# A change to a kernel

A Trainium2 kernel in Tile. Each change is traced through the code before it is run; then its result is given, and at the end why.

## The inputs

From the reference program:

~~~python
kernel_name = 'mk_adaln_d2_jaxref_r8_9d8ab7'
~~~

The reference program's inputs, by name, type and shape:

~~~text
L0_attn_x: float32 [8, 512, 128]
L0_attn_ln1_w: float32 [128]
L0_attn_ln1_b: float32 [128]
L0_attn_ln2_w: float32 [128]
L0_attn_ln2_b: float32 [128]
L0_attn_q_w: float32 [128, 128]
L0_attn_q_b: float32 [128]
L0_attn_k_w: float32 [128, 128]
L0_attn_k_b: float32 [128]
L0_attn_v_w: float32 [128, 128]
L0_attn_v_b: float32 [128]
L0_attn_o_w: float32 [128, 128]
L0_attn_o_b: float32 [128]
L0_attn_in_proj_w: float32 [128, 512]
L0_attn_conv_w: float32 [256, 4]
L0_attn_conv_b: float32 [256]
L0_attn_x_proj_w: float32 [256, 40]
L0_attn_dt_w: float32 [8, 256]
L0_attn_dt_b: float32 [256]
L0_attn_A_log: float32 [256, 16]
L0_attn_D_param: float32 [256]
L0_attn_ssm_out_w: float32 [256, 128]
L0_attn_mix_weight: float32 [128]
L0_attn_ffn_w1: float32 [128, 512]
L0_attn_ffn_b1: float32 [512]
L0_attn_ffn_w2: float32 [512, 128]
L0_attn_ffn_b2: float32 [128]
L0_ffn_Wr1: float32 [128, 32]
L0_ffn_br1: float32 [32]
L0_ffn_Wr2: float32 [32, 8]
L0_ffn_br2: float32 [8]
L0_ffn_Ws1: float32 [128, 512]
L0_ffn_bs1: float32 [512]
L0_ffn_Ws2: float32 [512, 128]
L0_ffn_bs2: float32 [128]
L0_ffn_We1: float32 [8, 128, 512]
L0_ffn_be1: float32 [8, 512]
L0_ffn_We2: float32 [8, 512, 128]
L0_ffn_be2: float32 [8, 128]
L0_c: float32 [8, 128]
L0_wmod: float32 [128, 768]
L1_attn_Wq: float32 [128, 128]
L1_attn_bq: float32 [128]
L1_attn_Wk: float32 [128, 128]
L1_attn_bk: float32 [128]
L1_attn_Wv: float32 [128, 128]
L1_attn_bv: float32 [128]
L1_ffn_W_r: float32 [128, 128]
L1_ffn_W_k: float32 [128, 128]
L1_ffn_W_v: float32 [128, 128]
L1_ffn_mu_r: float32 [128]
L1_ffn_mu_k: float32 [128]
L1_c: float32 [8, 128]
L1_wmod: float32 [128, 768]
~~~

## The kernel

This version passes the check below. Parts that the changes do not touch are left out, as marked.

~~~python
from contextlib import ExitStack
from itertools import chain
import concourse.bass as bass
import concourse.tile as tile
from concourse import mybir
from concourse._compat import with_exitstack
F32 = mybir.dt.float32
BF16 = mybir.dt.bfloat16
U32 = mybir.dt.uint32
AF = mybir.ActivationFunctionType
ALU = mybir.AluOpType
AX = mybir.AxisListType
PSUM = bass.MemoryType.PSUM
DRAM = bass.MemoryType.DRAM
P = 128
NB = 8
T = 512
NTT = T // P
C = 128
NH, HD = 16, 8
NG = NH // 4
HV = HD + 1
DI, DS, DC, DR = 256, 16, 4, 8
NDI = DI // P
NE = 8
FF = 512
NFF = FF // P
H1, D1 = 8, 16
PADS = 65 - NB
NEG = -1.0e30
EPS = 1e-5
MIX, REST, SECOND = range(3)
_VEC = [
# ... lines 34 to 38 left out
_WA = [
# ... lines 40 to 42 left out
_WB = [("qkv", 3 * C), ("r", C), ("k", C), ("v", C)]
_ROW = [("v_b", NH * HV), ("br2", NE), ("qkv_b", 3 * C)]
_CONST = [
    ("ident", P), ("centre", P), ("mean", 1), ("den", 4), ("iota", NE),
]
_MASK = [("mask", P), ("maskT", P)]
def _cols(spec):
    at, out = 0, {}
    for name, n in spec:
        out[name] = (at, at + n)
        at += n
    return out, at
VEC, NVEC = _cols(_VEC)
WA, NWA = _cols(_WA)
WB, NWB = _cols(_WB)
ROW, NROW = _cols(_ROW)
CST, NCST = _cols(_CONST)
MSK, NMSK = _cols(_MASK)
class Step(float):
    def __new__(cls, cost, lag=0.0, pe=None):
        self = super().__new__(cls, cost)
        self.lag, self.pe = lag, cost if pe is None else pe
        return self
SOON = 0.06
# ... lines 67 to 84 left out
):
    nc = tc.nc
    const = ctx.enter_context(tc.tile_pool(name="const", bufs=1))
    pmm = ctx.enter_context(tc.tile_pool(name="pmm", bufs=3, space=PSUM))
    dram = ctx.enter_context(tc.tile_pool(name="dram", bufs=2, space=DRAM))
    io = ctx.enter_context(tc.tile_pool(name="io", bufs=1))
    lnp = ctx.enter_context(tc.tile_pool(name="lnp", bufs=1))
    cst_sb = const.tile([P, NCST], F32, name="cst_sb")
    nc.sync.dma_start(out=cst_sb, in_=cst)
    vec_sb = const.tile([P, NVEC], F32, name="vec_sb")
    nc.scalar.dma_start(out=vec_sb, in_=vec)
    wa_sb = const.tile([P, NWA], F32, name="wa_sb")
    nc.scalar.dma_start(out=wa_sb, in_=wa)
    dtw_sb = const.tile([DR, DI], F32, name="dtw_sb")
    nc.gpsimd.dma_start(out=dtw_sb, in_=dtw)
    wr2_sb = const.tile([32, NE], F32, name="wr2_sb")
    nc.gpsimd.dma_start(out=wr2_sb, in_=wr2)
    row_sb = const.tile([P, NROW], F32, name="row_sb")
    nc.gpsimd.dma_start(out=row_sb, in_=row.partition_broadcast(P))
    def cv(name, j=0, n=1):
        a, _ = VEC[name]
        return vec_sb[:, a + j : a + j + n]
    def cw(name):
        a, b = WA[name]
        return wa_sb[:, a:b]
    def cc(name):
        a, b = CST[name]
        return cst_sb[:, a:b]
    def crow(name):
        a, b = ROW[name]
        return row_sb[:, a:b]
# ... lines 116 to 120 left out
    ident_b = const.tile([P, P], BF16, name="ident_b")
    nc.vector.tensor_copy(ident_b, ident)
    masks_b = const.tile([P, NMSK], BF16, name="masks_b")
    mask_b, maskT_b = (masks_b[:, a:b] for a, b in (MSK["mask"], MSK["maskT"]))
    own = const.tile([P, 10 + NG + NDI * DS + NB], F32, name="own")
# ... lines 126 to 128 left out
    omu = own[:, 4:6]
    mhalf = own[:, 6:10]
    nc.gpsimd.memset(mhalf, -0.5)
    xT = const.tile([P, NB, T], F32, name="xT")
    def mm_tile(name):
        return pmm.tile([P, 512], F32, tag="mm", name=name)
    mods = []
    with tc.tile_pool(name="modp", bufs=1) as modp:
        msk_sb = modp.tile([P, NMSK], F32, name="msk_sb")
        nc.gpsimd.dma_start(out=msk_sb, in_=msk)
        nc.vector.tensor_copy(masks_b, msk_sb)
        for l in range(2):
            wm = modp.tile([P, 6, C], F32, name=f"wm{l}")
            nc.sync.dma_start(out=wm, in_=wmod[l].rearrange("p (j c) -> p j c", j=6))
            ct = modp.tile([P, NB], F32, name=f"ct{l}")
            nc.sync.dma_start(out=ct, in_=cT[l])
            st = modp.tile([P, NB], F32, name=f"st{l}")
# ... lines 146 to 151 left out
            md = const.tile([P, 6, NB], F32, name=f"mod{l}")
# ... lines 153 to 155 left out
            for j in (2, 5):
                sg = modp.tile([P, NB], F32, name=f"sg{l}_{j}")
                nc.vector.tensor_scalar(sg, md[:, j, :], 0.0, 2.0, ALU.is_ge, ALU.mult)
                ab = modp.tile([P, NB], F32, name=f"ab{l}_{j}")
# ... lines 160 to 165 left out
    def mod(l, j, b):
        return mods[l][:, j, b : b + 1]
# ... lines 168 to 176 left out
    nc.vector.tensor_scalar(omu[:, 0:1], cv("mu_r"), -1.0, 1.0, ALU.mult, ALU.add)
    nc.vector.tensor_scalar(omu[:, 1:2], cv("mu_k"), -1.0, 1.0, ALU.mult, ALU.add)
    def weave(*parts):
        live = []
        for k, (pieces, whole, begin, end) in enumerate(parts):
            live.append([begin, k, iter(pieces), (end - begin) / whole, 0.0])
        now = 0.0
        while live:
            part = min(live, key=lambda p: (p[0] + SOON * max(0.0, p[4] - now), p[1]))
            cost = next(part[2], None)
            if cost is None:
                live.remove(part)
                continue
            part[0] += cost * part[3]
            now += getattr(cost, "pe", cost)
            part[4] = now + getattr(cost, "lag", 0.0)
    marks = []
    def mark(ins):
        marks[:] = [ins.ins]
    def paced(pieces):
        pieces, cost = iter(pieces), 0.0
        while cost is not None:
            if marks:
                with tc.issue_after(marks[0]):
                    cost = next(pieces, None)
            else:
                cost = next(pieces, None)
            if cost is not None:
                yield cost
    def alone(*parts):
        for _ in chain(*parts):
            pass
    def normalised(src, name, lane, cost=0.9, n=T, ring=mm_tile, wait=0.0):
# ... lines 210 to 213 left out
        sq = lnp.tile([P, T], F32, tag=f"ln_s{lane}", name=f"{name}_s")
        nc.scalar.activation(sq[:, :n], mps, AF.Square)
        d = lnp.tile([P, T], F32, tag=f"ln_d{lane}", name=f"{name}_d")[:, :n]
# ... lines 217 to 220 left out
        for j, (_, lo) in enumerate(blocks):
# ... lines 222 to 228 left out
        sd = lnp.tile([P, NTT], F32, tag=f"ln_r{lane}", name=f"{name}_r")
        nj = len(blocks)
        nc.vector.tensor_scalar(sd[:, :nj], vps[:, :nj], EPS, None, ALU.add)
        nc.gpsimd.tensor_tensor(sd[:, :nj], sd[:, :nj], mhalf[:, :nj], ALU.pow)
        yield Step(cost + wait, 5.0, 0.9)
        rps = ring(f"{name}_rb")
        for j, (k, lo) in enumerate(blocks):
# ... lines 236 to 244 left out
        return d
    def layernorm(dst, src, scale, bias, name, lane, cost=0.9, n=T, ring=mm_tile, wait=0.0):
        d = yield from normalised(src, name, lane, cost, n, ring, wait)
        nc.scalar.activation(dst, d, AF.Identity, bias=bias, scale=scale)
        yield Step(cost, 1.3, 0.0)
    U = T // NB
    NQ = NB // 2
    wb_sb = const.tile([P, NWB], F32, name="wb_sb")
    at2 = []
    def cwb(name):
        lo, hi = WB[name]
        return wb_sb[:, lo:hi]
    def half(k):
        return slice(U * k, U * k + U)
    def attention2(s, at):
        hT = at.tile([P, 2, T], F32, tag="pr", name=f"hT{s}", bufs=2)[:, 0, :]
        yield from layernorm(hT, xT[:, s, :], mod(1, 1, s), mod(1, 0, s), f"lnc{s}", SECOND)
        kv = at.tile([P, NB, 2, C], F32, tag="kv", name=f"kv{s}", bufs=1)
        q = at.tile([P, NQ, C], F32, tag="q2", name=f"q2_{s}", bufs=1)
        bias = crow("qkv_b").unsqueeze(1)
        for i0 in range(0, NB, 2):
            ps = mm_tile(f"kv{s}_{i0}")
            for i in range(2):
                for k in range(2):
                    nc.tensor.matmul(
                        ps[half(k), 2 * C * i : 2 * C * (i + 1)],
                        lhsT=hT[:, (i0 + i) * U : (i0 + i + 1) * U],
                        rhs=cwb("qkv")[:, C:],
                        start=True,
                        stop=True,
                    )
            nc.vector.tensor_add(
                kv[:, i0 : i0 + 2, :, :].rearrange("p i k c -> p i (k c)"),
                ps.rearrange("p (i c) -> p i c", i=2),
                bias[:, :, C:].to_broadcast([P, 2, 2 * C]),
            )
            yield Step(0.9, 0.8)
        ps = mm_tile(f"q2{s}")
        for i in range(NQ):
            for k in range(2):
                nc.tensor.matmul(
                    ps[half(k), C * i : C * (i + 1)],
                    lhsT=hT[:, (NQ * k + i) * U : (NQ * k + i + 1) * U],
                    rhs=cwb("qkv")[:, :C],
                    start=True,
                    stop=True,
                )
        nc.vector.tensor_add(
            q, ps.rearrange("p (i c) -> p i c", i=NQ), bias[:, :, :C].to_broadcast([P, NQ, C])
        )
        yield Step(0.9, 3.0)
        yield from paced(attended(s, at, q, kv))
    def attended(s, at, q, kv):
        sc = at.tile([P, NQ, NB, H1], F32, tag="sc", name=f"sc{s}", bufs=1)
        def summed(last):
            i, pr = last
            nc.vector.tensor_reduce(
                sc[:, i, :, :].rearrange("p j h -> p (j h)"),
                pr.rearrange("p j (h d) -> p (j h) d", d=D1),
                AX.X,
                ALU.add,
            )
        last = None
        for i in range(NQ):
            pr = at.tile([P, NB, C], F32, tag="pr", name=f"pr{s}_{i}", bufs=2)
# ... lines 310 to 317 left out
        scale = float(D1) ** -0.5
        s3 = [P, NQ, NB, H1]
        mx = at.tile([P, NQ, H1], F32, tag="mx", name=f"mx{s}", bufs=1)
# ... lines 321 to 324 left out
        nc.scalar.activation(sc, sc, AF.Exp, scale=scale)
        nc.scalar.activation(mx, mx, AF.Exp, scale=-scale)
        sm = at.tile([P, NQ, H1], F32, tag="sm", name=f"sm{s}", bufs=1)
# ... lines 328 to 333 left out
        ao = at.tile([P, NQ, C], F32, tag="ao", name=f"ao1_{s}", bufs=1)
        def gathered(last):
            i, pr = last
            nc.vector.tensor_reduce(ao[:, i, :], pr.rearrange("p j c -> p c j"), AX.X, ALU.add)
        last = None
        for i in range(NQ):
            pr = at.tile([P, NB, C], F32, tag="pr", name=f"pv{s}_{i}", bufs=2)
# ... lines 341 to 354 left out
        kept = dram.tile([NB, U, C], F32, tag=f"ao{s}", name=f"kept{s}", bufs=1)
# ... lines 356 to 360 left out
    def load_x(b):
        xin = io.tile([P, NTT, C], F32, tag="xio", name=f"xin{b}")
        nc.sync.dma_start(out=xin, in_=x[b].rearrange("(j p) c -> p j c", p=P))
        ps = mm_tile(f"xT{b}")
        for j in range(NTT):
            nc.tensor.transpose(ps[:, j * P : (j + 1) * P], xin[:, j, :], ident)
        nc.scalar.copy(xT[:, b, :], ps)
    with ExitStack() as l0:
        banks = l0.enter_context(ExitStack())
        psc = banks.enter_context(tc.tile_pool(name="psc", bufs=2, space=PSUM))
        pacc = banks.enter_context(tc.tile_pool(name="pacc", bufs=1, space=PSUM))
        act = l0.enter_context(tc.tile_pool(name="act", bufs=1))
        ssm = l0.enter_context(tc.tile_pool(name="ssm", bufs=2))
        wk = l0.enter_context(tc.tile_pool(name="wk", bufs=2))
        a2 = l0.enter_context(tc.tile_pool(name="a2", bufs=2))
        mpad = const.tile([P, NTT, 4, 32], F32, name="mpad")
        nc.gpsimd.memset(mpad, 0.0)
        def quadrant(i):
            return slice(32 * i, 32 * i + 32)
        def attention(b):
            h, xn = ready[b]
            va = act.tile([P, NTT, NH * HV + 32 - HV], F32, tag="va", name=f"va{b}", bufs=2)
# ... lines 383 to 400 left out
            def projections(g):
# ... lines 402 to 405 left out
                qT = act.tile([P, T], F32, tag="qT", name=f"qT{b}_{g}", bufs=2)
# ... lines 407 to 412 left out
                kT = act.tile([P, T], F32, tag="kT", name=f"kT{b}_{g}", bufs=2)
# ... lines 414 to 416 left out
            def products(name, mask, parts):
                tiles = [
                    psc.tile([P, 2, 512], F32, tag="sc", name=f"{name}_{pr}") for pr in range(2)
# ... lines 420 to 438 left out
            STEPS = ((0, 1), (2,), (3,))
            def maxima(g, step, lag=0.0):
                qT, kT = qTs[g], kTs[g]
                parts, c0 = [], 0
                for qi in STEPS[step]:
                    n = (qi + 1) * P
                    parts.append((c0, n, c0 + qi * P, qT[:, qi * P : n], kT[:, :n]))
                    c0 += n
                tiles = products(f"s{b}_{g}_{step}", mask_b, parts)
                for qi, (a, n, _, _, _) in zip(STEPS[step], parts):
                    for pr in range(2):
                        mark(
                            nc.vector.tensor_reduce(
                                mpad[:, qi, 2 * pr : 2 * pr + 2, HD : HD + 1],
                                tiles[pr][:, :, a : a + n],
                                AX.X,
                                ALU.max,
                                negate=True,
                            )
                        )
                yield Step(0.6 + 0.25 * c0 / P, 2.2 + lag)
            def shifts(g):
                ps = mm_tile(f"mT{b}_{g}")
                for qi in range(NTT):
                    nc.tensor.transpose(
                        ps[:, qi * P : (qi + 1) * P],
                        mpad[:, qi, :, :].rearrange("p i d -> p (i d)"),
                        ident,
                    )
                mark(nc.vector.tensor_add(qTs[g], qTs[g], ps))
                avs[g] = pacc.tile([P, T], F32, tag="acc", name=f"av{b}_{g}")
                yield Step(1.2, 3.0, 0.5)
            exs = {}
            def exponentials(g, step, lag):
# ... lines 473 to 481 left out
                for pr in range(2):
                    t = wk.tile([P, 2, T], F32, tag="ex", name=f"ex{b}_{g}_{step}_{pr}")
# ... lines 484 to 487 left out
            def values(g, step):
# ... lines 489 to 502 left out
                if step == len(STEPS) - 1:
                    a = act.tile([P, T], F32, tag="at", name=f"at{b}_{g}", bufs=3)
                    nc.scalar.copy(a, avs.pop(g))
                    sums[g] = a
            def projected(g):
                a = sums.pop(g)
                dps = mm_tile(f"den{b}_{g}")
                for j in range(NTT):
                    nc.tensor.matmul(
                        dps[:, 4 * j : 4 * j + 4],
                        lhsT=a[:, j * P : (j + 1) * P],
                        rhs=den_w,
                        start=True,
                        stop=True,
                    )
                rd = wk.tile([P, NTT * 4], F32, tag="rd", name=f"rd{b}_{g}")
                nc.vector.reciprocal(rd, dps[:, : NTT * 4])
                yield Step(0.9, 2.2)
                rps = mm_tile(f"rb{b}_{g}")
                for j in range(NTT):
                    for i in range(4):
                        nc.tensor.matmul(
                            rps[quadrant(i), j * P : (j + 1) * P],
                            lhsT=rd[:, 4 * j + i : 4 * j + i + 1].to_broadcast([P, 32]),
                            rhs=ident,
                            start=True,
                            stop=True,
                        )
                mark(nc.vector.tensor_mul(a, a, rps))
                yield Step(0.9, 2.2)
                sums[g] = a
                if g % 2 == 0:
                    return
                ps = mm_tile(f"ao{b}_{g}")
                for k in (g - 1, g):
                    nc.tensor.matmul(
                        ps,
                        lhsT=cw("o")[:, k * C : (k + 1) * C],
                        rhs=sums.pop(k),
                        start=(k == g - 1),
                        stop=(k == g),
                    )
                if g == 1:
                    ao = wk.tile([P, T], F32, tag="th", name=f"ao_sb{b}")
                    nc.scalar.activation(ao, ps, AF.Identity, bias=ob_a, scale=alpha)
                    nc.gpsimd.tensor_add(h, h, ao)
                else:
                    nc.vector.scalar_tensor_tensor(h, ps, alpha, h, op0=ALU.mult, op1=ALU.add)
                yield 1.8
            def one(pieces, lag=0.0):
                for cost in pieces:
                    yield Step(cost, max(lag, getattr(cost, "lag", 0.0)))
                    break
# ... lines 556 to 558 left out
            for g in range(NG):
# ... lines 560 to 574 left out
                if g + 1 < NG:
                    yield from maxima(g + 1, len(STEPS) - 1, 0.8)
                yield from others
            yield from projected(NG - 1)
        def ssm_inputs(b, xn):
            xc, zs = [], []
            for c in range(NDI):
                ps = mm_tile(f"xs{b}_{c}")
# ... lines 583 to 585 left out
                t = act.tile([P, T], F32, tag=f"xc{c}", name=f"xc{b}_{c}")
# ... lines 587 to 600 left out
            for c in range(NDI):
# ... lines 602 to 609 left out
                t = act.tile([P, T], F32, tag=f"zs{c}", name=f"zs{b}_{c}")
# ... lines 611 to 624 left out
            xd = wk.tile([80, T], F32, tag="xd", name=f"xd_sb{b}", bufs=1)
            nc.scalar.copy(xd, ps[:80, :])
            yield Step(1.7, 1.5)
            bc = dram.tile([2, DS, T], F32, tag="bc", name=f"bc{b}")
# ... lines 629 to 631 left out
            for c in range(NDI):
# ... lines 633 to 640 left out
                e = wk.tile([P, T], F32, tag="th", name=f"dte{b}_{c}")
                nc.scalar.activation(e, ps, AF.Abs, bias=cv("dt_b", c))
                nc.scalar.activation(e, e, AF.Exp, scale=-1.0)
                u = act.tile([P, T], F32, tag=f"dt{c}", name=f"dtu{b}_{c}")
                nc.scalar.activation(u, ps, AF.Relu, bias=cv("dt_b", c))
                w = act.tile([P, T], F32, tag=f"dtx{c}", name=f"dtw{b}_{c}")
# ... lines 647 to 659 left out
        def ssm_scan(b, h, xc, zs, bc, dt, dtx):
            NN = 2
            units = [(n0, c) for n0 in range(0, DS, NN) for c in range(NDI)]
            das, bcs, summed = {}, {}, []
            def decays(n0, c):
                da = ssm.tile([P, NN, T], F32, tag="da", name=f"da{b}_{n0}_{c}", bufs=4)
                for n in range(NN):
                    nc.scalar.activation(
                        da[:, n, :], dt[c], AF.Exp, scale=A_sb[:, c, n0 + n : n0 + n + 1]
                    )
                das[n0, c] = da
            def add(n0, c, hs):
                y = xc[c]
                if n0 == 0:
                    nc.vector.scalar_tensor_tensor(
                        y, y, cv("D", c), hs[:, 0, :], op0=ALU.mult, op1=ALU.add
                    )
                    nc.gpsimd.tensor_add(y, y, hs[:, 1, :])
                else:
                    nc.vector.tensor_add(hs[:, 0, :], hs[:, 0, :], hs[:, 1, :])
                    nc.gpsimd.tensor_add(y, y, hs[:, 0, :])
            decays(*units[0])
            for u, (n0, c) in enumerate(units):
                if c == 0:
                    bcs = [
                        ssm.tile([P, NN, T], F32, tag=f"bc{k}", name=f"bc{b}_{n0}_{k}")
# ... lines 686 to 694 left out
                hs = ssm.tile([P, NN, T], F32, tag="hs", name=f"hs{b}_{n0}_{c}", bufs=3)
# ... lines 696 to 717 left out
            for c in range(NDI):
# ... lines 719 to 724 left out
                )
            nc.vector.scalar_tensor_tensor(h, ps, beta, h, op0=ALU.mult, op1=ALU.add)
            yield 1.0
        def head(b):
            load_x(b)
            yield Step(0.5, 1.5)
            h = act.tile([P, T], F32, tag="h", name=f"h{b}", bufs=3)
            yield from layernorm(h, xT[:, b, :], mod(0, 1, b), mod(0, 0, b), f"lna{b}", MIX)
            xn = act.tile([P, T], F32, tag="xn", name=f"xn{b}", bufs=2)
            yield from layernorm(xn, h, cv("ln1_w"), cv("ln1_b"), f"ln1{b}", MIX)
            ready[b] = (h, xn)
        def tail(b, h):
            h2 = wk.tile([P, T], F32, tag="tr", name=f"h2{b}", bufs=1)
            yield from layernorm(h2, h, cv("ln2_w"), cv("ln2_b"), f"ln2{b}", REST, 1.4, wait=1.6)
            hid = []
            for m in range(NFF):
                ps = mm_tile(f"f1{b}_{m}")
                nc.tensor.matmul(
                    ps, lhsT=cw("f1")[:, m * P : (m + 1) * P], rhs=h2, start=True, stop=True
                )
                t = wk.tile([P, T], F32, tag="hid", name=f"hid{b}_{m}", bufs=4)
                nc.scalar.activation(t, ps, AF.Gelu, bias=cv("ffn_b1", m))
                hid.append(t)
            yield Step(3.4, 2.5)
            ps = mm_tile(f"f2{b}")
            for m in range(NFF):
                nc.tensor.matmul(
                    ps,
                    lhsT=cw("f2")[:, m * C : (m + 1) * C],
                    rhs=hid[m],
                    start=(m == 0),
                    stop=(m == NFF - 1),
                )
            nc.vector.scalar_tensor_tensor(h, ps, cv("ffn_b2"), h, op0=ALU.add, op1=ALU.add)
            nc.vector.scalar_tensor_tensor(
                xT[:, b, :], h, mod(0, 2, b), xT[:, b, :], op0=ALU.mult, op1=ALU.add
            )
            yield Step(3.4, 2.5)
            hm = act.tile([P, T], F32, tag="hm", name=f"hm{b}")
            yield from layernorm(
                hm, xT[:, b, :], mod(0, 4, b), mod(0, 3, b), f"lnb{b}", REST, 1.4, wait=1.6
            )
            yield from routing(b, hm)
        def routing(b, hm):
            ps = mm_tile(f"r1{b}")
            nc.tensor.matmul(ps[:32, :], lhsT=cw("r1"), rhs=hm, start=True, stop=True)
            r1 = wk.tile([32, T], F32, tag="tr", name=f"r1_sb{b}", bufs=1)
# ... lines 772 to 783 left out
            def wide(t):
                return t.unsqueeze(2).to_broadcast(sh)
            def over(t):
                return t.unsqueeze(1).to_broadcast(sh)
            lg = wk.tile(sh, F32, tag="lg", name=f"lg_sb{b}", bufs=1)
# ... lines 789 to 791 left out
            st = wk.tile([P, 6, NTT], F32, tag="rst", name=f"rst{b}")
# ... lines 793 to 800 left out
            top = wk.tile(sh, F32, tag="top", name=f"top{b}", bufs=1)
            ti = wk.tile(sh, U32, tag="ti", name=f"ti{b}", bufs=1)
# ... lines 803 to 805 left out
            tf = wk.tile(sh, F32, tag="tf", name=f"tf{b}", bufs=1)
# ... lines 807 to 814 left out
            we = wk.tile(sh, F32, tag="we", name=f"we{b}")
# ... lines 816 to 821 left out
        def dispatch(b, we):
            ps = mm_tile(f"wT{b}")
            for j in range(NTT):
                nc.tensor.transpose(ps[:NE, j * P : (j + 1) * P], we[:, j, :], ident)
            wT = wk.tile([NE, T], F32, tag="tr", name=f"wT_sb{b}", bufs=1)
            nc.scalar.copy(wT, ps[:NE, :])
            wd = dram.tile([NE, T], F32, tag="wd", name=f"wd{b}")
            nc.sync.dma_start(out=wd, in_=wT)
            return wd
        def experts(b, hm, we):
            acc = wk.tile([P, T], F32, tag="moe", name=f"moe{b}", bufs=1)
            wd = None
            for e in range(NE + 1):
                we1 = wk.tile([P, FF], F32, tag="we1", name=f"we1{b}_{e}")
                nc.sync.dma_start(out=we1, in_=w1[:, e, :])
                we2 = wk.tile([P, NFF, C], F32, tag="we2", name=f"we2{b}_{e}")
                nc.sync.dma_start(out=we2, in_=w2[:, e, :, :])
                hid = []
                for m in range(NFF):
                    ps = mm_tile(f"e1{b}_{e}_{m}")
                    nc.tensor.matmul(
                        ps, lhsT=we1[:, m * P : (m + 1) * P], rhs=hm, start=True, stop=True
                    )
                    t = wk.tile([P, T], F32, tag="hid", name=f"eh{b}_{e}_{m}", bufs=4)
                    nc.scalar.activation(t, ps, AF.Silu, bias=cv("b1", e * NFF + m))
                    hid.append(t)
                yield Step(3.4, 2.6)
                if e == 1:
                    wd = dispatch(b, we)
                    yield 0.5
                if e:
                    wb = wk.tile([P, T], F32, tag="wb", name=f"wb{b}_{e}")
                    nc.sync.dma_start(out=wb, in_=wd[e - 1 : e, :].partition_broadcast(P))
                ps = mm_tile(f"e2{b}_{e}")
                for m in range(NFF):
                    nc.tensor.matmul(
                        ps,
                        lhsT=we2[:, m, :],
                        rhs=hid[m],
                        start=(m == 0),
                        stop=(m == NFF - 1),
                    )
                if e:
                    nc.vector.scalar_tensor_tensor(
                        wb, ps, cv("b2", e), wb, op0=ALU.add, op1=ALU.mult
                    )
                    nc.gpsimd.tensor_add(acc, acc, wb)
                else:
                    nc.vector.tensor_scalar(acc, ps, cv("b2", 0), None, ALU.add)
                yield Step(3.4, 0.8)
            nc.vector.scalar_tensor_tensor(
                xT[:, b, :], acc, mod(0, 5, b), xT[:, b, :], op0=ALU.mult, op1=ALU.add
            )
        ready, inputs, routed = {}, {}, {}
        nc.sync.dma_start(out=wb_sb, in_=wb)
        def finish(b, h):
            yield from tail(b, h)
            yield from experts(b, *routed.pop(b))
        def some(pieces, n):
            for _ in range(n):
                cost = next(pieces, None)
                if cost is None:
                    break
                yield cost
        def after(b):
            yield from ssm_inputs(b, ready[b][1])
        BEGUN = 7
        ahead = attention(0)
        alone(head(0), after(0), some(ahead, BEGUN))
        with tc.manual_schedule(engines={mybir.EngineType.PE, mybir.EngineType.Activation, mybir.EngineType.DVE}):
            behind = None
            for b in range(NB):
                h = ready[b][0]
                parts = [(ahead, 64.3, 0.0, 1.0)]
                parts.append((paced(ssm_scan(b, h, *inputs.pop(b))), 19.3, 0.0, 0.83))
                if b + 1 < NB:
                    parts.append((head(b + 1), 9.5, 0.1, 0.55))
                if b >= 2:
                    parts.append((attention2(b - 2, a2), 23.4, 0.0, 1.0))
                if b + 1 < NB:
                    parts.append((after(b + 1), 9.8, 0.8, 0.97))
                    ahead = attention(b + 1)
                    parts.append((some(ahead, BEGUN), 7.3, 0.85, 1.0))
                if behind:
                    parts.append((behind, 92.0, 0.0, 1.0))
                weave(*parts)
                behind = finish(b, h)
            banks.close()
            pl1 = l0.enter_context(tc.tile_pool(name="pl1", bufs=5, space=PSUM))
            def l1_tile(name):
                return pl1.tile([P, 512], F32, tag="mm", name=name)
            LAST = NB - 1
            def halves_of(pool, tag, name, bufs):
                t = pool.tile([P, 2, T], F32, tag=tag, name=name, bufs=bufs)
                return t[:, 0, :], t[:, 1, :]
            def kept2(name):
                t = wk.tile([P, 2, T], F32, tag="ex", name=name)
                return t.rearrange("p k t -> p (k t)").rearrange("p (i k u) -> p i k u", k=2, u=U)
            now, past = kept2("now"), kept2("past")
            x7, x0 = (
                act.tile([P, T], F32, tag=f"xc{k}", name=f"xz{k}").rearrange(
                    "p (i u) -> p i u", u=U
                )
                for k in range(2)
            )
            nc.vector.memset(past[:, :, 1, 0:1], 0.0)
            gate = own[:, 10 + NG + NDI * DS :]
            nc.vector.tensor_scalar(gate, mods[1][:, 5, :], 0.5, None, ALU.mult)
            def eights(i):
                return xT[:, i, :].rearrange("p (u s) -> p s u", s=NB)
            def rows(t):
                return t.rearrange("(u s) c -> u s c", s=NB)
            def mixed_channels(name, n, cur, prev, t, r):
                for k, mu in enumerate(("mu_r", "mu_k")):
                    tk = t[k] if len(cur.shape) == 2 else t[k].rearrange(
                        "p (a b) -> p a b", a=cur.shape[1]
                    )
                    nc.scalar.activation(tk, prev, AF.Identity, scale=omu[:, k : k + 1])
                    nc.vector.scalar_tensor_tensor(
                        tk, cur, cv(mu), tk, op0=ALU.mult, op1=ALU.add
                    )
                yield 0.9
                ps = l1_tile(f"ck{name}")[:, :n]
                nc.tensor.matmul(ps, lhsT=cwb("k"), rhs=t[1], start=True, stop=True)
                nc.vector.tensor_scalar(t[1], ps, 0.0, None, ALU.max)
                nc.scalar.activation(t[1], t[1], AF.Square)
                ps = l1_tile(f"cr{name}")[:, :n]
                nc.tensor.matmul(ps, lhsT=cwb("r"), rhs=t[0], start=True, stop=True)
                nc.scalar.activation(r, ps, AF.Tanh, scale=0.5)
                yield 1.8
                ps = l1_tile(f"cv{name}")[:, :n]
                nc.tensor.matmul(ps, lhsT=cwb("v"), rhs=t[1], start=True, stop=True)
                nc.vector.scalar_tensor_tensor(r, r, 1.0, ps, op0=ALU.add, op1=ALU.mult)
                yield 0.9
            def stored(name, r, n, o, outs):
                ps = l1_tile(f"oT{name}")
                for j in range(n):
                    nc.tensor.transpose(
                        ps[:, j * P : (j + 1) * P], r[:, j * P : (j + 1) * P], ident
                    )
                nc.scalar.copy(o[:, :n, :], ps[:, : n * P].rearrange("p (j c) -> p j c", c=C))
                for k in range(2):
                    nc.sync.dma_start(out=outs[k], in_=o[half(k), :n, :])
            def late(tag, name):
                return act.tile([P, T], F32, tag=tag, name=name)
            def fetched(i0):
                two = halves_of(ssm, "bc0", f"ai{i0}", 2)
                for i, ai in zip((i0, i0 + 1), two):
                    ai = ai.rearrange("p (j c) -> p j c", c=C)
                    for s in range(LAST):
                        nc.sync.dma_start(out=ai[half(s % 2), s // 2, :], in_=at2[s][i])
                    fetch[i] = ai
            fetch = {}
            def mixing(i, lane):
                N = LAST * U
                M = N - U
                ai = fetch.pop(i)
                xa, hp = (t[:, :N] for t in halves_of(ssm, "da", f"xa{i}", 4))
                ps = l1_tile(f"aoT{i}")
                for j in range(LAST // 2):
                    nc.tensor.transpose(ps[:, j * P : (j + 1) * P], ai[:, j, :], ident)
                nc.tensor.transpose(ps[:, N - U : N], ai[:U, LAST // 2, :], ident[:U, :U])
                nc.vector.scalar_tensor_tensor(
                    xa.rearrange("p (s u) -> p s u", u=U),
                    ps[:, :N].rearrange("p (s u) -> p s u", u=U),
                    mod(1, 2, i),
                    eights(i)[:, :LAST, :],
                    op0=ALU.mult,
                    op1=ALU.add,
                )
                yield 0.9
                yield from layernorm(
                    hp, xa, mod(1, 4, i), mod(1, 3, i), f"lnd{i}", lane, 0.9, N, l1_tile
                )
                nc.scalar.copy(x0[:, i, :], xa[:, :U])
                nc.scalar.copy(now[:, i, 1, :], hp[:, :U])
                nc.scalar.copy(past[:, i, 0, :], hp[:, N - U :])
                t = [v[:, :M] for v in halves_of(ssm, "hs", f"mix{i}", 3)]
                r = late(f"zs{i % 2}", f"rg{i}")[:, :M]
                yield from mixed_channels(i, M, hp[:, U:], hp[:, :M], t, r)
                nc.vector.scalar_tensor_tensor(
                    r, r, gate[:, i : i + 1], xa[:, U:], op0=ALU.mult, op1=ALU.add
                )
                yield 0.9
                o = late(f"dt{i % 2}", f"xout{i}").rearrange("p (j c) -> p j c", c=C)
                stored(
                    i, r, M // P, o, [rows(out[i])[:, 1 + k : LAST : 2, :] for k in range(2)]
                )
                yield 0.9
            def pair(i, lanes):
                both = [mixing(i + k, lanes[k]) for k in range(2)]
                for k in range(2):
                    yield next(both[k])
                if i + 2 < NB:
                    fetched(i + 2)
                while both:
                    for m in both[:]:
                        cost = next(m, None)
                        if cost is None:
                            both.remove(m)
                        else:
                            yield cost
            def through(sp):
                yield from attention2(sp, a2)
                fetched(0)
            SHARE = 4
            weave(
                (behind, 92.0, 0.0, 1.0),
                (
                    chain(through(LAST - 1), *(pair(i, (MIX, SECOND)) for i in range(0, SHARE, 2))),
                    23.4 + 11.7 * SHARE, 0.0, 1.0,
                ),
            )
            def wide(j):
                return mods[1][:, j, :].unsqueeze(2).to_broadcast([P, NB, U])
            def closing():
                ps = l1_tile("aoT_z")
                for j in range(NQ):
                    nc.tensor.transpose(ps[:, j * P : (j + 1) * P], at2[LAST][:, j, :], ident)
                def queries(t):
                    return t.rearrange("p (k j) u -> p j k u", k=2)
                nc.vector.tensor_mul(
                    queries(x7), ps.rearrange("p (j k u) -> p j k u", k=2, u=U), queries(wide(2))
                )
                nc.vector.tensor_add(
                    x7, x7, xT.rearrange("p i (u s) -> p i u s", s=NB)[:, :, :, LAST]
                )
                yield 0.9
                d = yield from normalised(
                    x7.rearrange("p i u -> p (i u)"), "lnz", SECOND, 0.9, T, l1_tile
                )
                d = d.rearrange("p (i u) -> p i u", u=U)
                nc.vector.tensor_mul(d, d, wide(4))
                nc.vector.tensor_add(now[:, :, 0, :], d, wide(3))
                nc.scalar.copy(past[:, :, 1, 1:], now[:, :, 0, : U - 1])
                yield 0.9
            def closed(k):
                four = slice(NQ * k, NQ * (k + 1))
                def flat(t):
                    return t[:, four].rearrange("p i k u -> p (i k u)")
                t = halves_of(ssm, "hs", f"mix_z{k}", 3)
                r = late(f"zs{k}", f"rg_z{k}")
                yield from mixed_channels(f"_z{k}", T, flat(now), flat(past), t, r)
                r3 = r.rearrange("p (i c) -> p i c", i=NQ)
                nc.vector.tensor_mul(
                    r3, r3, gate[:, four].unsqueeze(2).to_broadcast([P, NQ, 2 * U])
                )
                for j, x in enumerate((x7, x0)):
# ... lines 1070 to 1072 left out
                o = late(f"dt{k}", f"xout_z{k}").rearrange("p (j c) -> p j c", c=C)
                stored(
                    f"_z{k}", r, NQ, o,
                    [
                        out[four].rearrange("i (u s) c -> u s i c", s=NB)[:, s]
# ... lines 1078 to 1081 left out
            weave(
                (attention2(LAST, a2), 23.4, 0.0, 1.0),
                *(
                    (pair(i, (MIX, REST)), 23.4, 0.15 + 0.45 * k, 0.7 + 0.45 * k)
                    for k, i in enumerate(range(SHARE, NB, 2))
# ... lines 1087 to 1090 left out
def _pad_heads(w, n=32):
    import numpy as np
    out = np.zeros(w.shape[:-1] + (NH, n), w.dtype)
    out[..., :HD] = w.reshape(w.shape[:-1] + (NH, HD))
    return out.reshape(w.shape[:-1] + (NH * n,))
def _columns(v):
    return v.reshape(-1, P).T
def _rows(w):
    return w.reshape(-1, P, w.shape[-1]).transpose(1, 0, 2).reshape(P, -1)
def _constants():
    import numpy as np
    c = np.zeros((P, NCST), np.float32)
    def put(name, a):
        lo, hi = CST[name]
        c[: a.shape[0], lo:hi] = a
    at = np.arange(P)
# ... lines 1107 to 1110 left out
    put("iota", np.tile(np.arange(NE), (P, 1)))
    return c
def _masks():
    import numpy as np
    at = np.arange(P)
    m = np.where(at[None, :] > at[:, None], NEG, 0.0).astype(np.float32)
    return np.concatenate([m, m.T], axis=1)
def _laid_out(g):
    import numpy as np
    def cat(spec, parts):
        out = np.concatenate([parts[name] for name, _ in spec], axis=1)
        assert out.shape[1] == sum(n for _, n in spec)
        return np.ascontiguousarray(out)
# ... lines 1124 to 1157 left out
    wb = cat(_WB, {
        "qkv": np.concatenate([g["L1_attn_Wq"].T, g["L1_attn_Wk"].T, g["L1_attn_Wv"].T], axis=1),
        "r": g["L1_ffn_W_r"].T, "k": g["L1_ffn_W_k"].T, "v": g["L1_ffn_W_v"].T,
    })
# ... lines 1162 to 1180 left out
def kernel(**inputs):
# ... lines 1182 to 1188 left out
    for name, a in laid.items():
        arrays[f"in_{name}_dram"] = a
        args.append(
            nc.dram_tensor(
# ... lines 1193 to 1195 left out
    args.append(nc.dram_tensor("out_0_dram", (NB, T, C), F32, kind="ExternalOutput").ap())
# ... lines 1197 to 1201 left out
~~~

## The check

Each version is built for the chip and then run in the instruction-level simulator with its race detector on. The run must end, and the outputs must be finite and agree with the reference within bounds. A version can fail by a data race, a semaphore race, a deadlock, NaN or inf, wrong values, a read of memory that it has not written, or a refusal by the build. The simulator fills memory that was never written with NaN and refuses most reads of bytes that still belong to an earlier tile. Tile gives a tile its slot at its first write; tiles of one tag take their slots in the order in which the code first writes them, while other ready work may be reordered; a deadlock over slots is found when the kernel is built.

## Change 1, to the kernel above

~~~diff
--- before.py
+++ after.py
@@ -576,6 +576,7 @@
                     yield from maxima(g + 1, len(STEPS) - 1, 0.8)
                 yield from others
             yield from projected(NG - 1)
+            joined[b] = joined.get(b, 0) + 1
         def ssm_inputs(b, xn):
             xc, zs = [], []
             for c in range(NDI):
@@ -724,6 +725,7 @@
                     stop=(c == NDI - 1),
                 )
             nc.vector.scalar_tensor_tensor(h, ps, beta, h, op0=ALU.mult, op1=ALU.add)
+            joined[b] = joined.get(b, 0) + 1
             yield 1.0
         def head(b):
             load_x(b)
@@ -742,7 +744,11 @@
                 nc.tensor.matmul(
                     ps, lhsT=cw("f1")[:, m * P : (m + 1) * P], rhs=h2, start=True, stop=True
                 )
-                t = wk.tile([P, T], F32, tag="hid", name=f"hid{b}_{m}", bufs=4)
+                if b < NB - 1:
+                    t = wk.tile([P, T], F32, tag="hid", name=f"hid{b}_{m}", bufs=4)
+                else:
+                    tag = ("dt0", "dt1", "dtx0", "dtx1")[m]
+                    t = act.tile([P, T], F32, tag=tag, name=f"hid{b}_{m}")
                 nc.scalar.activation(t, ps, AF.Gelu, bias=cv("ffn_b1", m))
                 hid.append(t)
             yield Step(3.4, 2.5)
@@ -760,7 +766,7 @@
                 xT[:, b, :], h, mod(0, 2, b), xT[:, b, :], op0=ALU.mult, op1=ALU.add
             )
             yield Step(3.4, 2.5)
-            hm = act.tile([P, T], F32, tag="hm", name=f"hm{b}")
+            hm = act.tile([P, T], F32, tag="hm" if b < NB - 1 else "zs0", name=f"hm{b}")
             yield from layernorm(
                 hm, xT[:, b, :], mod(0, 4, b), mod(0, 3, b), f"lnb{b}", REST, 1.4, wait=1.6
             )
@@ -873,10 +879,17 @@
                 xT[:, b, :], acc, mod(0, 5, b), xT[:, b, :], op0=ALU.mult, op1=ALU.add
             )
         ready, inputs, routed = {}, {}, {}
+        joined = {}
+        done = [False] * NB
         nc.sync.dma_start(out=wb_sb, in_=wb)
         def finish(b, h):
+            while b not in joined or joined[b] < 2:
+                yield Step(0.3, 1.0, 0.0)
             yield from tail(b, h)
+            while b and not done[b - 1]:
+                yield Step(0.3, 1.0, 0.0)
             yield from experts(b, *routed.pop(b))
+            done[b] = True
         def some(pieces, n):
             for _ in range(n):
                 cost = next(pieces, None)
@@ -889,70 +902,74 @@
         ahead = attention(0)
         alone(head(0), after(0), some(ahead, BEGUN))
         with tc.manual_schedule(engines={mybir.EngineType.PE, mybir.EngineType.Activation, mybir.EngineType.DVE}):
-            behind = None
-            for b in range(NB):
+            behind, LAST = None, NB - 1
+            for b in range(LAST):
                 h = ready[b][0]
                 parts = [(ahead, 64.3, 0.0, 1.0)]
                 parts.append((paced(ssm_scan(b, h, *inputs.pop(b))), 19.3, 0.0, 0.83))
-                if b + 1 < NB:
-                    parts.append((head(b + 1), 9.5, 0.1, 0.55))
+                parts.append((head(b + 1), 9.5, 0.1, 0.55))
                 if b >= 2:
-                    parts.append((attention2(b - 2, a2), 23.4, 0.0, 1.0))
-                if b + 1 < NB:
-                    parts.append((after(b + 1), 9.8, 0.8, 0.97))
-                    ahead = attention(b + 1)
-                    parts.append((some(ahead, BEGUN), 7.3, 0.85, 1.0))
+                    parts.append((attention2(b - 2, a2), 23.4, 0.03, 1.0))
+                parts.append((after(b + 1), 9.8, 0.8, 0.97))
+                ahead = attention(b + 1)
+                parts.append((some(ahead, BEGUN), 7.3, 0.85, 1.0))
                 if behind:
                     parts.append((behind, 92.0, 0.0, 1.0))
                 weave(*parts)
                 behind = finish(b, h)
-            banks.close()
-            pl1 = l0.enter_context(tc.tile_pool(name="pl1", bufs=5, space=PSUM))
+            pl1 = []
             def l1_tile(name):
-                return pl1.tile([P, 512], F32, tag="mm", name=name)
-            LAST = NB - 1
+                if not pl1:
+                    assert joined[LAST] == 2
+                    banks.close()
+                    pl1.append(l0.enter_context(tc.tile_pool(name="pl1", bufs=5, space=PSUM)))
+                return pl1[0].tile([P, 512], F32, tag="mm", name=name)
+            SHARE = 4
             def halves_of(pool, tag, name, bufs):
                 t = pool.tile([P, 2, T], F32, tag=tag, name=name, bufs=bufs)
                 return t[:, 0, :], t[:, 1, :]
-            def kept2(name):
-                t = wk.tile([P, 2, T], F32, tag="ex", name=name)
-                return t.rearrange("p k t -> p (k t)").rearrange("p (i k u) -> p i k u", k=2, u=U)
-            now, past = kept2("now"), kept2("past")
-            x7, x0 = (
-                act.tile([P, T], F32, tag=f"xc{k}", name=f"xz{k}").rearrange(
-                    "p (i u) -> p i u", u=U
-                )
-                for k in range(2)
-            )
-            nc.vector.memset(past[:, :, 1, 0:1], 0.0)
+            kept2 = {}
+            def begun():
+                for name in ("now", "past"):
+                    t = wk.tile([P, 2, T], F32, tag="ex", name=name)
+                    kept2[name] = t.rearrange("p k t -> p (k t)").rearrange(
+                        "p (i k u) -> p i k u", k=2, u=U
+                    )
+                for k, name in enumerate(("x7", "x0")):
+                    t = act.tile([P, T], F32, tag=f"xc{k}", name=name)
+                    kept2[name] = t.rearrange("p (i u) -> p i u", u=U)
+                nc.vector.memset(kept2["past"][:, :, 1, 0:1], 0.0)
+                nc.vector.tensor_scalar(gate, mods[1][:, 5, :], 0.5, None, ALU.mult)
+                kept2["w"] = act.tile([P, 4, C], F32, tag="at", name="wmix", bufs=3)
+                for k, name in enumerate(("r", "k")):
+                    for j, mu in enumerate((cv(f"mu_{name}"), omu[:, k : k + 1])):
+                        nc.scalar.activation(
+                            kept2["w"][:, 2 * k + j, :], cwb(name), AF.Identity, scale=mu
+                        )
             gate = own[:, 10 + NG + NDI * DS :]
-            nc.vector.tensor_scalar(gate, mods[1][:, 5, :], 0.5, None, ALU.mult)
             def eights(i):
                 return xT[:, i, :].rearrange("p (u s) -> p s u", s=NB)
             def rows(t):
                 return t.rearrange("(u s) c -> u s c", s=NB)
-            def mixed_channels(name, n, cur, prev, t, r):
-                for k, mu in enumerate(("mu_r", "mu_k")):
-                    tk = t[k] if len(cur.shape) == 2 else t[k].rearrange(
-                        "p (a b) -> p a b", a=cur.shape[1]
-                    )
-                    nc.scalar.activation(tk, prev, AF.Identity, scale=omu[:, k : k + 1])
-                    nc.vector.scalar_tensor_tensor(
-                        tk, cur, cv(mu), tk, op0=ALU.mult, op1=ALU.add
-                    )
-                yield 0.9
+            def mixed_channels(name, n, cur, prev, kk, r):
+                def product(k, ps):
+                    for j, rhs in enumerate((cur, prev)):
+                        nc.tensor.matmul(
+                            ps, lhsT=kept2["w"][:, 2 * k + j, :], rhs=rhs,
+                            start=(j == 0), stop=(j == 1),
+                        )
                 ps = l1_tile(f"ck{name}")[:, :n]
-                nc.tensor.matmul(ps, lhsT=cwb("k"), rhs=t[1], start=True, stop=True)
-                nc.vector.tensor_scalar(t[1], ps, 0.0, None, ALU.max)
-                nc.scalar.activation(t[1], t[1], AF.Square)
+                product(1, ps)
+                nc.vector.tensor_scalar(kk, ps, 0.0, None, ALU.max)
+                nc.scalar.activation(kk, kk, AF.Square)
                 ps = l1_tile(f"cr{name}")[:, :n]
-                nc.tensor.matmul(ps, lhsT=cwb("r"), rhs=t[0], start=True, stop=True)
+                product(0, ps)
                 nc.scalar.activation(r, ps, AF.Tanh, scale=0.5)
-                yield 1.8
+                yield Step(2.7, 1.6)
                 ps = l1_tile(f"cv{name}")[:, :n]
-                nc.tensor.matmul(ps, lhsT=cwb("v"), rhs=t[1], start=True, stop=True)
+                nc.tensor.matmul(ps, lhsT=cwb("v"), rhs=kk, start=True, stop=True)
                 nc.vector.scalar_tensor_tensor(r, r, 1.0, ps, op0=ALU.add, op1=ALU.mult)
-                yield 0.9
+                yield Step(0.9, 0.6)
             def stored(name, r, n, o, outs):
                 ps = l1_tile(f"oT{name}")
                 for j in range(n):
@@ -963,7 +980,7 @@
                 for k in range(2):
                     nc.sync.dma_start(out=outs[k], in_=o[half(k), :n, :])
             def late(tag, name):
-                return act.tile([P, T], F32, tag=tag, name=name)
+                return act.tile([P, T], F32, tag=tag, name=name, bufs=2)
             def fetched(i0):
                 two = halves_of(ssm, "bc0", f"ai{i0}", 2)
                 for i, ai in zip((i0, i0 + 1), two):
@@ -975,7 +992,9 @@
             def mixing(i, lane):
                 N = LAST * U
                 M = N - U
-                ai = fetch.pop(i)
+                while i not in fetch:
+                    yield Step(0.3, 1.0, 0.0)
+                ai = fetch[i]
                 xa, hp = (t[:, :N] for t in halves_of(ssm, "da", f"xa{i}", 4))
                 ps = l1_tile(f"aoT{i}")
                 for j in range(LAST // 2):
@@ -989,52 +1008,53 @@
                     op0=ALU.mult,
                     op1=ALU.add,
                 )
-                yield 0.9
+                opened[i] = True
+                if i % 2 and i + 3 < NB:
+                    fetched(i + 3)
+                yield Step(0.9, 1.8, 0.5)
                 yield from layernorm(
                     hp, xa, mod(1, 4, i), mod(1, 3, i), f"lnd{i}", lane, 0.9, N, l1_tile
                 )
-                nc.scalar.copy(x0[:, i, :], xa[:, :U])
-                nc.scalar.copy(now[:, i, 1, :], hp[:, :U])
-                nc.scalar.copy(past[:, i, 0, :], hp[:, N - U :])
-                t = [v[:, :M] for v in halves_of(ssm, "hs", f"mix{i}", 3)]
-                r = late(f"zs{i % 2}", f"rg{i}")[:, :M]
-                yield from mixed_channels(i, M, hp[:, U:], hp[:, :M], t, r)
+                nc.scalar.copy(kept2["x0"][:, i, :], xa[:, :U])
+                nc.scalar.copy(kept2["now"][:, i, 1, :], hp[:, :U])
+                nc.scalar.copy(kept2["past"][:, i, 0, :], hp[:, N - U :])
+                kk = ssm.tile([P, 2, T], F32, tag="hs", name=f"kk{i}", bufs=3)[:, 0, :M]
+                r = late("qT", f"rg{i}")[:, :M]
+                yield from mixed_channels(i, M, hp[:, U:], hp[:, :M], kk, r)
                 nc.vector.scalar_tensor_tensor(
                     r, r, gate[:, i : i + 1], xa[:, U:], op0=ALU.mult, op1=ALU.add
                 )
-                yield 0.9
-                o = late(f"dt{i % 2}", f"xout{i}").rearrange("p (j c) -> p j c", c=C)
+                yield Step(0.3, 1.0, 0.0)
+                o = late("kT", f"xout{i}").rearrange("p (j c) -> p j c", c=C)
                 stored(
                     i, r, M // P, o, [rows(out[i])[:, 1 + k : LAST : 2, :] for k in range(2)]
                 )
-                yield 0.9
-            def pair(i, lanes):
-                both = [mixing(i + k, lanes[k]) for k in range(2)]
-                for k in range(2):
-                    yield next(both[k])
-                if i + 2 < NB:
-                    fetched(i + 2)
-                while both:
-                    for m in both[:]:
-                        cost = next(m, None)
-                        if cost is None:
-                            both.remove(m)
-                        else:
-                            yield cost
+                yield Step(0.6)
+            opened = {}
             def through(sp):
+                while not done[sp]:
+                    yield Step(0.3, 1.0, 0.0)
                 yield from attention2(sp, a2)
-                fetched(0)
-            SHARE = 4
+                begun()
+                for i in range(0, 4, 2):
+                    fetched(i)
+            h = ready[LAST][0]
             weave(
+                (ahead, 64.3, 0.0, 0.86),
+                (paced(ssm_scan(LAST, h, *inputs.pop(LAST))), 19.3, 0.0, 0.74),
+                (attention2(LAST - 2, a2), 23.4, 0.03, 0.8),
                 (behind, 92.0, 0.0, 1.0),
-                (
-                    chain(through(LAST - 1), *(pair(i, (MIX, SECOND)) for i in range(0, SHARE, 2))),
-                    23.4 + 11.7 * SHARE, 0.0, 1.0,
+                (finish(LAST, h), 92.0, 0.87, 1.85),
+                (through(LAST - 1), 23.4, 1.02, 1.3),
+                *(
+                    (mixing(i, (MIX, SECOND)[i % 2]), 11.0, 1.33 + 0.13 * i, 1.6 + 0.13 * i)
+                    for i in range(SHARE)
                 ),
             )
             def wide(j):
                 return mods[1][:, j, :].unsqueeze(2).to_broadcast([P, NB, U])
             def closing():
+                x7, now, past = kept2["x7"], kept2["now"], kept2["past"]
                 ps = l1_tile("aoT_z")
                 for j in range(NQ):
                     nc.tensor.transpose(ps[:, j * P : (j + 1) * P], at2[LAST][:, j, :], ident)
@@ -1059,18 +1079,20 @@
                 four = slice(NQ * k, NQ * (k + 1))
                 def flat(t):
                     return t[:, four].rearrange("p i k u -> p (i k u)")
-                t = halves_of(ssm, "hs", f"mix_z{k}", 3)
-                r = late(f"zs{k}", f"rg_z{k}")
-                yield from mixed_channels(f"_z{k}", T, flat(now), flat(past), t, r)
+                kk = ssm.tile([P, 2, T], F32, tag="hs", name=f"kk_z{k}", bufs=3)[:, 0, :]
+                r = late("qT", f"rg_z{k}")
+                yield from mixed_channels(
+                    f"_z{k}", T, flat(kept2["now"]), flat(kept2["past"]), kk, r
+                )
                 r3 = r.rearrange("p (i c) -> p i c", i=NQ)
                 nc.vector.tensor_mul(
                     r3, r3, gate[:, four].unsqueeze(2).to_broadcast([P, NQ, 2 * U])
                 )
-                for j, x in enumerate((x7, x0)):
+                for j, x in enumerate((kept2["x7"], kept2["x0"])):
                     r2 = r3[:, :, j * U : (j + 1) * U]
                     nc.vector.tensor_add(r2, r2, x[:, four])
                 yield 0.9
-                o = late(f"dt{k}", f"xout_z{k}").rearrange("p (j c) -> p j c", c=C)
+                o = late("kT", f"xout_z{k}").rearrange("p (j c) -> p j c", c=C)
                 stored(
                     f"_z{k}", r, NQ, o,
                     [
@@ -1079,11 +1101,14 @@
                     ],
                 )
                 yield 0.9
+            def plain(pieces):
+                for cost in pieces:
+                    yield float(cost)
             weave(
-                (attention2(LAST, a2), 23.4, 0.0, 1.0),
+                (plain(attention2(LAST, a2)), 23.4, 0.0, 1.0),
                 *(
-                    (pair(i, (MIX, REST)), 23.4, 0.15 + 0.45 * k, 0.7 + 0.45 * k)
-                    for k, i in enumerate(range(SHARE, NB, 2))
+                    (plain(mixing(i, (MIX, REST)[i % 2])), 11.0, 0.1 + 0.4 * (k // 2), 0.5 + 0.4 * (k // 2))
+                    for k, i in enumerate(range(SHARE, NB))
                 ),
             )
             alone(closing())
~~~

### Trace

1. The diff, hunk by hunk:
- `attention` and `ssm_scan` each raise `joined[b]` at their end.
- `tail` for b=7 puts `hid` in act tags dt0, dt1, dtx0, dtx1, and `hm` in zs0.
- `finish` polls `joined` and `done`.
- The block loop stops at b=6. `attention2` starts at 0.03.
- `l1_tile` closes `banks` (psc, pacc) and opens pl1 on its first call.
- `begun()` makes now, past (wk "ex"), x7, x0 (xc0, xc1), the gate and `wmix` (act "at").
- `mixed_channels` multiplies by weights with mu folded in.
- `late` uses qT/kT with bufs=2.
- `mixing` polls `fetch` and calls `fetched(i + 3)`. `pair` goes.
- One large weave holds block 7, `finish(6)`, `finish(7)`, `through(6)` and mixing 0..3. The final weave is wrapped in `plain`.

2. Can a polling loop run for ever? Each poll yields `Step(0.3, 1.0, 0.0)`, so `part[0]` grows and other parts reach the minimum. `finish(b)` for b=0..6 starts after weave b has exhausted attention(b) and ssm_scan(b), so `joined[b]` is 2 at once. For b=0, `while b and ...` is skipped. For b=7, `joined` comes from two parts of the same weave that wait on nothing. `experts(7)` needs `done[6]`, `through(6)` needs `done[6]`, and mixing needs `through`. The chain is acyclic. It is also Python only and leaves no instruction behind.

3. Is h of block 7 complete when `tail(7)` reads it? attention adds to h inside `projected(NG - 1)` before the increment. The scan writes `scalar_tensor_tensor(h, ps, beta, h...)` just before its own. Both writes are traced first, so the dependency is seen.

4. Does the first `l1_tile` meet `assert joined[LAST] == 2`? Its first caller is a mixing, after `through(6)`, which follows `done[6]` (nominal 1.0) and all of `attention2(6)` (to 1.3). attention(7) ends near 0.86 and the scan near 0.74, so the assertion holds by a wide margin. PSUM before: 3 + 2*2 + 1 = 8 banks. After: 3 + 5 = 8. psc and pacc tiles are used only by attention in the printed lines, and that part has ended. `finish(7)` keeps using pmm, which stays open.

5. Tag reuse by `tail(7)`. dt0, dt1, dtx0, dtx1 and zs0 hold scan inputs of block 7, and `tail(7)` starts after the scan generator is exhausted. No later tile takes these tags, since `late` left them. `hm` of block 6 stays in its own tag for `experts(6)`. `hid` of `experts(6)` keeps the wk tag, so the four-slot ring is not interleaved by `tail(7)`.

6. "tr" has bufs=1, and h2_7 may interleave with wT_6. Would wT_6 be written between h2_7's write and its matmuls? `experts` is 9*6.8+0.5 = 61.7 of about 92 units, so `dispatch(6)` falls near 40.5/92 = 0.44. `tail(7)` starts after 0.86. The same distance covers r1 and the REST lane. "we" has two buffers, and we_6 is read at dispatch.

7. `begun()`: "ex" has two slots, both taken by now and past after attention has ended. xc0 and xc1 are free after the scan. wmix is 4*128*4 = 2048 B, the size of the other "at" tiles, and one of three slots. No new SBUF tag appears. `gate` is assigned after the `def` but before the weave runs it. The gate bytes are written before `mixing` reads them. now and past: mixing writes now's k=1 and past's k=0. `closing` writes the rest except past column 0, which the memset covers. All eight i are covered before `closed`.

8. Are the weights right? Partition is the contracted channel, and `scale=mu` is per partition, so the product is W^T(mu*cur) + W^T((1-mu)*prev). j=0 is mu with cur and j=1 is omu with prev. Index k=0 is r and k=1 is k, matching `product(0)` for cr and `product(1)` for ck. Each PSUM tile gets start on j=0 and stop on j=1 with no other group opened there. The first matmul clears the bits and the second adds, which is how the Trainium skill's PSUM page describes a group. Widths are 384 or 512 fp32, at most one bank. The ACT operands are SBUF with [P,1] scales, which is legal.

9. Mixing 0 and 2 share lane MIX, whose ln tiles are in a bufs=1 pool. Could mixing(2) take the lane before mixing(0) has read d? The rate is 0.27/11 = 0.0245 per unit. mixing(0) opens at 1.33, its layernorm ends near 5.4 units (five 0.9 steps, as head's 9.5 suggests), or 1.46. mixing(2) opens at 1.59. All of 0..3 enter `fetch` together, so a late `through` would compress them. `through` starts at 1.02 against `finish(6)` ending at 1.0, and a poll moves it only 0.0036. A slip up to about 0.12 is tolerated, and polls there are few. `finish(7)` runs to 1.85 and keeps `now` moving, so lag penalties expire.

10. qT with bufs=2: r of mixing(2) is written near 1.72, and mixing(0) issues `stored` near 1.56. kT follows likewise. "hs" bufs=3: kk3 comes near 1.85, well after kk0. "da" has four slots for four xa tiles, and xa4 follows the whole weave. Final weave: mixing 4 and 5 run 0.1 to 0.46, 6 and 7 start at 0.5, lanes MIX and REST, with `finish(7)` ended.

11. Fetching: `fetched(0)` and `fetched(2)` fill bc0's two slots after the scan. `fetched(4)` comes in mixing(1) after its transposes, with mixing(0) opened 0.13 earlier. `fetched(6)` is in mixing(3). at2 has entries 0..6 by then, since attention2(5) ends near 0.8 and attention2(6) just before. The wait on slot release sits on the DMA side while PE moves on.

12. Unseen lines: `normalised`, `attended` and `products` are partly left out, so PSUM tiles held over a yield cannot be checked. pl1 has five banks, and about two mixings overlap at a time.

13. Nothing fails on the printed lines. The riskiest access is a bufs=1 lane tile shared by mixing 0 and 2; the start times `1.33 + 0.13 * i` against `through` at 1.02 to 1.3 close it. The remaining risk is a slot deadlock at build if the real step costs drift. The forecast is that it passes.

Verdict before the run: it passes the check (chance of passing: 82 in 100).

### Result

The version deadlocked.

~~~text
DeadlockException: Deadlock detected!
Tile ai6_11595 (needed by I-11596, InstDMACopy from kernel.py::989) is waiting for a slot of tag 'bc0' of pool 'ssm' (bufs=2); all of that tag's slots are held by ai2_11325, ai4_11352.
Tile we17_8_11674 (needed by I-11675, InstDMACopy from kernel.py::842) is waiting for a slot of tag 'we1' of pool 'wk' (bufs=2); all of that tag's slots are held by we17_6_11494, we17_7_11567.
Tile lnd2_d_11480 (needed by I-11481, InstTensorCopy from kernel.py::217) is waiting for a slot of tag 'ln_d0' of pool 'lnp' (bufs=1); all of that tag's slots are held by lnd0_d_11422.
Tile we27_8_11676 (needed by I-11677, InstDMACopy from kernel.py::844) is waiting for a slot of tag 'we2' of pool 'wk' (bufs=2); all of that tag's slots are held by we27_6_11496, we27_7_11569.
Tile wb7_8_11709 (needed by I-11710, InstDMACopy from kernel.py::860) is waiting for a slot of tag 'wb' of pool 'wk' (bufs=2); all of that tag's slots are held by wb7_6_11552, wb7_7_11632.
Tile e17_6_3_11510 (needed by I-11511, InstMatmult from kernel.py::848) is waiting for a slot of tag 'mm' of pool 'pmm' (bufs=3); all of that tag's slots are held by e17_6_0_11498, e17_6_1_11502, e17_6_2_11506.
If the tiles on a line above must be live at the same time, raise bufs= for their tag or give some of them another tag.
  line 1222, in kernel: with tile.TileContext(nc) as tc:
~~~

## Trying a fix

The message has `lnd2_d` waiting for the only slot of `ln_d0`, held by `lnd0_d`. `mixing(0)` and `mixing(2)` both use lane `MIX`, and only `1.33 + 0.13 * i` separates them. Until `through` calls `fetched`, all four mixings poll, and each poll raises `part[0]`, so the gap of 0.26 is spent; the nearby `e17_6` tiles show `finish(7)` already in expert 6. Step 9 saw the pair but trusted the times. PE, ACT and DVE keep traced order, so a blocked write to `lnd2_d` precedes what frees `lnd0_d`; the waits on `bc0`, `we1`, `we2`, `wb` and `mm` likely follow. A repair must make `mixing(i)` wait until `mixing(i - 2)` is traced, which also bounds `qT` and `kT`. `attention2(5)` before `through(6)`, and `dispatch(6)` before `tail(7)`, rest on times alike.

~~~diff
--- before.py
+++ after.py
@@ -252,4 +252,5 @@
     wb_sb = const.tile([P, NWB], F32, name="wb_sb")
     at2 = []
+    passed = set()
     def cwb(name):
         lo, hi = WB[name]
@@ -295,4 +296,5 @@
         yield Step(0.9, 3.0)
         yield from paced(attended(s, at, q, kv))
+        passed.add(("second", s))
     def attended(s, at, q, kv):
         sc = at.tile([P, NQ, NB, H1], F32, tag="sc", name=f"sc{s}", bufs=1)
@@ -834,4 +836,5 @@
             wd = dram.tile([NE, T], F32, tag="wd", name=f"wd{b}")
             nc.sync.dma_start(out=wd, in_=wT)
+            passed.add(("routed", b))
             return wd
         def experts(b, hm, we):
@@ -885,4 +888,6 @@
         def finish(b, h):
             while b not in joined or joined[b] < 2:
+                yield Step(0.3, 1.0, 0.0)
+            while b and ("routed", b - 1) not in passed:
                 yield Step(0.3, 1.0, 0.0)
             yield from tail(b, h)
@@ -993,5 +998,5 @@
                 N = LAST * U
                 M = N - U
-                while i not in fetch:
+                while i not in fetch or (i > 1 and ("mixed", i - 2) not in passed):
                     yield Step(0.3, 1.0, 0.0)
                 ai = fetch[i]
@@ -1030,8 +1035,11 @@
                     i, r, M // P, o, [rows(out[i])[:, 1 + k : LAST : 2, :] for k in range(2)]
                 )
+                passed.add(("mixed", i))
                 yield Step(0.6)
             opened = {}
             def through(sp):
-                while not done[sp]:
+                while not (
+                    done[sp] and ("second", sp - 1) in passed and joined.get(LAST) == 2
+                ):
                     yield Step(0.3, 1.0, 0.0)
                 yield from attention2(sp, a2)
~~~

At most one even and one odd mixing are open at once, so each lane has one user, and `qT`, `kT`, `hs` and `da` have at most two. The new waits form no cycle: 0 and 1 need only `fetch`, 2 and 3 follow them, 4 to 7 likewise. No tile or byte is added. The remaining risk is another slot conflict in the long weave, such as PSUM tiles held over yields in left-out lines; none is named in the message, so passing is likely. Chance of passing: 85 in 100.

The patched version passed the check.

The run confirms that the patched version builds and passes, though it was not run on a chip. It does not separate spent polls from a lag, so "is spent" is unproven. The first write of `lnd2_d`, at line 217, is among the left-out lines; the message names it, and the activation in `layernorm` that reads `d` is printed. The patch cures the lane fault but orders more than that fault needs: `mixing(i)` waits for all of `mixing(i - 2)`, which gives up overlap after the layernorm. For the lane alone, the "must" in the try is too strong: it would be enough that the last use of `mixing(i - 2)`'s lane tiles is traced. The waits for `"second"`, `"routed"` and `joined` were not tested alone. `opened` is never read and could go.

## Why change 1 failed

The deciding rule comes from `bufs=1` on the lane tiles and from `manual_schedule`, which keeps PE, Activation and DVE in written order. On such an engine a first write that needs a held slot must not be traced before a use of the holding tile if that use is on the same engine or depends on work behind that write.

`weave` may switch parts at any yield, and the change made every mixing a part of its own. `while i not in fetch` guards the fetches and not the lane tiles.

Before the change, `pair` gave its two mixings different lanes, and `chain` ran the pairs of mixings 0 to 3 one after another. The final weave of that kernel already ran the pairs of 4 and 6 as separate parts on the same lanes, with only start fractions between them.

On a chip. The build stops while the instructions are being ordered, so no program exists and nothing reaches a chip.

The trace in hindsight. Step 9 found the right tile and asked the right question, then closed it with nominal times: "its layernorm ends near 5.4 units" and "mixing(2) opens at 1.59". Those times order nothing. `weave` picks by `p[0] + SOON * max(0.0, p[4] - now)`, and the printed `Step(cost + wait, 5.0, 0.9)` can add 0.06 * 5.0 = 0.30, more than the 0.26 between the two starts.

The trace called a slip of about 0.12 tolerable without bounding it. Its sentence that "lag penalties expire" gives no order either. The missing guard was visible: no line made one mixing wait for another on its lane.

Step 10 rests on the same nominal times for `qT`, `kT` and `hs`, so it proves no order either; in the patched version the wait for `mixing(i - 2)` supplies it. Steps 4, 6 and 11 leaned on nominal times too, and step 7 took it as given that attention had ended before `begun()`, which only those times suggested. Step 13 says that the start times "close it", but they are a pacing hint; it named slot deadlock as the remaining risk and gave it too little weight.

To carry over. When sequential generators become parallel parts of a weave under a fixed engine order, check every tag they share: without a slot for each part that may hold one at the same time, or an explicit guard in the code, the build can deadlock. Start fractions do not count as one, especially when a lag times `SOON` exceeds their spacing.
